# A change to a kernel

A Trainium2 kernel in raw Bass. Each change is traced through the code before it is run; then its result is given, and at the end why.

## The inputs

From the reference program:

~~~python
kernel_name = 'mk_xattn_seq_d2_seqx_r4_e066d5'
~~~

The reference program's inputs, by name, type and shape:

~~~text
x: float32 [8, 256, 512]
ctx_2048: float32 [8, 256, 512]
mask_1x1xSxS2_fc1: float32 [1, 1, 256, 256]
mask_Bx1xSxS2_ff1: float32 [8, 1, 256, 256]
mask_Bx1xSxS2_ff0: float32 [8, 1, 256, 256]
L0_xattn_ln1_s: float32 [512]
L0_xattn_ln1_b: float32 [512]
L0_xattn_w_qkv: float32 [512, 1536]
L0_xattn_b_qkv: float32 [1536]
L0_xattn_w_ao: float32 [512, 512]
L0_xattn_b_ao: float32 [512]
L0_xattn_ln2_s: float32 [512]
L0_xattn_ln2_b: float32 [512]
L0_xattn_w_q: float32 [512, 512]
L0_xattn_b_q: float32 [512]
L0_xattn_w_kv: float32 [512, 1024]
L0_xattn_b_kv: float32 [1024]
L0_xattn_w_co: float32 [512, 512]
L0_xattn_b_co: float32 [512]
L0_xattn_ln3_s: float32 [512]
L0_xattn_ln3_b: float32 [512]
L0_xattn_w1: float32 [512, 2048]
L0_xattn_b1: float32 [2048]
L0_xattn_w2: float32 [2048, 512]
L0_xattn_b2: float32 [512]
L1_xattn_Wq: float32 [512, 512]
L1_xattn_bq: float32 [512]
L1_xattn_Wk: float32 [512, 128]
L1_xattn_bk: float32 [128]
L1_xattn_Wv: float32 [512, 128]
L1_xattn_bv: float32 [128]
L1_xattn_Wo: float32 [512, 512]
L1_xattn_bo: float32 [512]
L1_xattn_gamma: float32 [512]
L1_xattn_beta: float32 [512]
~~~

## The kernel

This version passes the check below. Parts that the changes do not touch are left out, as marked.

~~~python
from collections import namedtuple
from contextlib import ExitStack, contextmanager
import concourse.bass as bass
import numpy as np
from concourse import mybir
F32 = mybir.dt.float32
F32R = mybir.dt.float32r
ALU = mybir.AluOpType
ACT = mybir.ActivationFunctionType
P = 128
BATCHES, TOKENS, D = 8, 256, 512
TOK = TOKENS // P
KT = D // P
# ... lines 14 to 19 stand in the diff
GELU_C, GELU_A = 0.7978845608028654, 0.044715
def at(batch, per, extra=0):
    r, k = batch
    return r * (2 * per) + (k * per + extra)
def wait(eng, sem, value):
    if not isinstance(value, int) or value > 0:
        eng.wait_ge(sem, value)
def passed(eng, sem, value, count):
    wait(eng, sem, value)
    if not isinstance(value, int):
        eng.sem_inc(count, 1)
def nxt(batch):
    return batch[0], batch[1] + 1
def prv(batch):
    return batch[0], batch[1] - 1
# ... lines 35 to 45 left out
def passes(nc, out, stationary, moving, first, last):
    (sh, sl), (mh, ml) = stationary, moving
    nc.tensor.matmul(out, sh, mh, start=first, stop=False)
    nc.tensor.matmul(out, sh, ml, start=False, stop=False)
    return nc.tensor.matmul(out, sl, mh, start=False, stop=last)
def chunks_of(w, high, low, rows, at_col, scale=None):
    n = w.shape[1]
    for k in range(rows // P):
        for c in range(0, n, 512):
# ... lines 55 to 73 stand in the diff
    return vector.rearrange("(a n) -> a n", a=1).broadcast_to([P, n])
def attention_stage(nc, ctx, name, shared, out, *, q_src, weights, biases, norm, mask, mask_kind,
                    enc, heads, kv_heads, first_stage=False):
    x, mean, rstd, stats, ident, banks = (shared[n] for n in ("x", "mean", "rstd", "stats", "ident", "banks"))
# ... lines 78 to 108 stand in the diff
    prob = sb("prob", [P, PROBS, TOK, TOKENS])
    ring = prob[:, :, :, :].rearrange("p s t n -> p s (t n)")
# ... lines 111 to 166 stand in the diff
    block = ctx.enter_context(nc.Block())
# ... lines 168 to 175 stand in the diff
            for b in range(BATCHES):
                sp.dma_start(x[:, TOK * b:TOK * (b + 1), :],
# ... lines 178 to 184 stand in the diff
            src = rows[n] if isinstance(n, int) else rows[bass.ds(n, 1)].rearrange("a p d -> (a p) d")
            sp.dma_start(enc_in[:, :], src).then_inc(s.enc_loaded, 16)
        def load_mask(b):
            n = at(b, 1)
            src = mask[0:1] if mask_kind == "shared" else mask[bass.ds(n, 1)] if not isinstance(n, int) else mask[n:n + 1]
# ... lines 190 to 221 stand in the diff
                load_enc(p, 1)
            for u in order:
                stack(u, p)
        over_batches(sp, step)
    @block.gpsimd
    def _(pool):
        if first_stage:
            nc.gpsimd.memset(ident[:, :], 0.0).then_inc(shared["ident_in"], 1)
            pool.wait_ge(shared["ident_in"], 1)
# ... lines 231 to 246 stand in the diff
            buf = p[1] % mask_bufs
            pool.wait_ge(s.mask_loaded, at(p, 16, 16) if mask_kind != "shared" else 16)
            pool.sem_inc(s.pool_passed, 1)
            a, c = (1.0, -10000.0) if multiply else (0.0, -1.0)
            nc.gpsimd.tensor_scalar(offset[:, buf, :, :], masks[:, buf, :, :], a, c, ALU.subtract,
                                    ALU.mult).then_inc(s.offset_in, 1)
        def bias_x(b):
            wait(pool, s.normed, at(b, TOK, TOK))
            for t in range(TOK):
                tile = x[:, bass.ds(at(b, TOK, t), 1), :] if not isinstance(at(b, 1), int) else x[:, at(b, TOK, t):at(b, TOK, t) + 1, :]
                nc.gpsimd.tensor_tensor(tile, tile, o_bias[:, :].rearrange("p (a d) -> p a d", a=1),
# ... lines 258 to 285 stand in the diff
        act.wait_ge(s.neg_bias, 1)
        def high(j, p):
            u = uses[j]
            bank = proj_bank[j % 2]
            act.wait_ge(s.proj_done, at(p, NP, j + 1))
            if u[0] in ("turn_x", "turn_enc"):
# ... lines 292 to 311 stand in the diff
        def evacuate(u, b):
            act.wait_ge(s.turned, at(b, NU, u + 1))
            if u % QUAD < 2:
# ... lines 315 to 362 stand in the diff
                    src = xn[:, t, :]
                else:
                    pe.wait_ge(s.enc_loaded, at(p, 16 * TOK, 16 * (t + 1)))
# ... lines 366 to 399 stand in the diff
            wait(pe, s.pt_odd if u % 2 else s.pt_even, at(b, NU // 2, u // 2))
            for kt in range(TOK):
                for t in range(TOK):
                    c = kt * TOKENS + t * P
                    ins = nc.tensor.transpose(pt_bank[u % 2][:, c:c + P], prob[:, u % PROBS, t, kt * P:(kt + 1) * P], ident[:, :])
            ins.then_inc(s.turned, 1)
        def times_values(q, b):
            g = q // QPG
            pe.wait_ge(s.pt_even, at(b, NU // 2, 2 * (q + 1)))
            pe.wait_ge(s.pt_odd, at(b, NU // 2, 2 * (q + 1)))
# ... lines 410 to 415 left out
            for kt in range(TOK):
                for i in range(QUAD):
                    u = q * QUAD + i
                    h = head_of(u)
                    if small:
                        c = HD * (1 - q % 2)
                        v = value[:, b[1] % 2, kt, h // REP, c:c + 2 * HD]
                    else:
                        v = value[:, b[1] % 2, kt, h * HD:(h + 1) * HD]
# ... lines 425 to 462 stand in the diff
        if norm:
            if first_stage:
                for i in range(TILES):
                    if i % TOK == 0:
                        dve.wait_ge(s.x_in, 16 * BATCHES)
# ... lines 468 to 479 stand in the diff
        def tile_of(arr, n):
            return arr[:, n:n + 1] if isinstance(n, int) else arr[:, bass.ds(n, 1)]
        def normalise(t, p):
            wait(dve, s.proj_done, at(prv(p), NP, index[("turn_x", 1)] + 1))
            n = at(p, TOK, t)
            src = x[:, n:n + 1, :] if isinstance(n, int) else x[:, bass.ds(n, 1), :]
# ... lines 486 to 488 left out
            else:
                ins = nc.vector.tensor_copy(dst, src)
            ins.then_inc(s.normed, 1)
        def low(j, p):
            u = uses[j]
            bank = proj_bank[j % 2]
# ... lines 495 to 504 stand in the diff
                return
            dve.wait_ge(s.high_done, at(p, NH, highs.index(u) + 1))
            if u[0] in ("turn_x", "turn_enc"):
                c = slice(u[1] * P, (u[1] + 1) * P)
# ... lines 509 to 517 stand in the diff
            ins.then_inc(s.proj_free, 1)
        def add_out(t, b):
            dve.wait_ge(s.out_done, at(b, TOK, t + 1))
# ... lines 521 to 527 stand in the diff
            n = at(b, TOK, t)
            tile = x[:, n, :] if isinstance(n, int) else x[:, bass.ds(n, 1), :]
            st = stats[:, n, :] if isinstance(n, int) else stats[:, bass.ds(n, 1), :]
            nc.vector.bn_stats(st, tile).then_inc(s.stats_done, 1)
# ... lines 532 to 597 stand in the diff
    done = shared["moments_done"]
    for i in range(TILES):
        nc.vector.bn_aggr(moments[:, i, :], stats[:, i, :]).then_inc(done, 1)
    shared["n_moments"] += TILES
    nc.vector.wait_ge(done, shared["n_moments"])
    nc.vector.tensor_copy(mean[:, :], moments[:, :, 0])
    return nc.vector.tensor_scalar(rstd[:, :], moments[:, :, 1], eps, None, ALU.add)
def mlp_stage(nc, ctx, shared, w1, b1, w2, b2, norm):
    x, mean, rstd, stats, ident, banks = (shared[n] for n in ("x", "mean", "rstd", "stats", "ident", "banks"))
    F = w1.shape[1]
    FT = F // P
    PAIRS = FT // 2
    HELD = 4
    def sb(n, shape, dt=F32):
        return ctx.enter_context(nc.sbuf_tensor(f"mlp_{n}", shape, dt))
# ... lines 613 to 615 left out
    xt_hi, xt_lo = sb("xt_hi", [P, KT, TOKENS], F32R), sb("xt_lo", [P, KT, TOKENS], F32R)
    ring = sb("ring", [P, STAGED, 2 * TOKENS])
# ... lines 618 to 621 left out
    hid_bank, out_bank, turn_bank = banks[0:4], [banks[4], banks[7]], banks[5:7]
# ... lines 623 to 627 left out
    chunks = (list(chunks_of(w1, w1_hi, w1_lo, D, 0)) + list(chunks_of(w2, w2_hi, w2_lo, F, 0, 0.5)))
# ... lines 629 to 638 left out
        for dst, src in ((b1_col[:, :], b1.rearrange("(j p) -> p j", p=P)), (b2_row[:, :], row_of(b2, D)),
                         (n_scale[:, :], row_of(norm[0], D)), (n_bias[:, :], row_of(norm[1], D))):
# ... lines 641 to 767 left out
        def normalise(t, p):
            wait(dve, s.turned, at(p, 2))
            n = at(p, TOK, t)
            src = x[:, n:n + 1, :] if isinstance(n, int) else x[:, bass.ds(n, 1), :]
            nc.vector.tensor_scalar(xn[:, t:t + 1, :], src, tile_of(mean, n), tile_of(rstd, n), ALU.subtract,
                                    ALU.mult).then_inc(s.normed, 1)
# ... lines 774 to 801 left out
    scale = ctx.enter_context(nc.sbuf_tensor("last_scale", [P, D], F32))
    bias = ctx.enter_context(nc.sbuf_tensor("last_bias", [P, D], F32))
# ... lines 804 to 841 left out
        before = set(nc.free_semaphores)
# ... lines 843 to 854 left out
def build(nc, a, out):
    with ExitStack() as ctx:
        shared = {"x_dram": a["x"]}
        for n, shape in (("x", [P, TILES, D]), ("mean", [P, TILES]), ("rstd", [P, TILES]),
                         ("stats", [P, TILES, 6]), ("moments", [P, TILES, 2]), ("ident", [P, P])):
            shared[n] = ctx.enter_context(nc.sbuf_tensor(n, shape, F32))
        shared["banks"] = [ctx.enter_context(nc.psum_tensor(f"bank{i}", [P, 512], F32)) for i in range(8)]
        shared["ident_in"] = ctx.enter_context(nc.semaphore("ident_in"))
        shared["moments_done"] = ctx.enter_context(nc.semaphore("moments_done"))
# ... lines 864 to 866 left out
        qkv, bqkv, kv, bkv = L0["w_qkv"], L0["b_qkv"], L0["w_kv"], L0["b_kv"]
# ... lines 868 to 896 left out
    for name, value in inputs.items():
# ... lines 898 to 904 left out
~~~

## The check

Each version is built for the chip and then run in the instruction-level simulator with its race detector on. The run must end, and the outputs must be finite and agree with the reference within bounds. A version can fail by a data race, a semaphore race, a deadlock, NaN or inf, wrong values, a read of memory that it has not written, or a refusal by the build. The simulator fills memory that was never written with NaN and refuses most reads of bytes that still belong to an earlier tile.

## Change 1, to the kernel above

~~~diff
--- before.py
+++ after.py
@@ -14,6 +14,7 @@
 TILES = BATCHES * TOK
 GROUPS = D // P
 QUAD = 4
+ROWS = 32
 PROBS = 4
 STAGED = 4
 BIG = 3.0e38
@@ -55,19 +56,22 @@
             m = min(512, n - c)
             yield (w[k * P:(k + 1) * P, c:c + m], high[:, k, at_col + c:at_col + c + m],
                    low[:, k, at_col + c:at_col + c + m], scale)
-def load_chunks(sp, chunks, ring, s):
-    for n, (src, _, _, _) in enumerate(chunks):
+def load_chunks(sp, chunks, ring, s, start=0, end=None):
+    for n, (src, _, _, _) in list(enumerate(chunks))[start:end]:
         wait(sp, s.w_split, n - STAGED + 1)
         sp.dma_start(ring[:, n % STAGED, 0:src.shape[1]], src).then_inc(s.w_in[n % STAGED], 16)
-def high_chunks(nc, act, chunks, ring, s):
-    for n, (src, high, _, scale) in enumerate(chunks):
+def landed(ring, n, shape):
+    chunk = ring[:, n % STAGED, 0:int(np.prod(shape[1:]))]
+    return chunk if len(shape) == 2 else chunk.rearrange("p (g c) -> p g c", g=shape[1])
+def high_chunks(nc, act, chunks, ring, s, start=0, end=None):
+    for n, (src, high, _, scale) in list(enumerate(chunks))[start:end]:
         act.wait_ge(s.w_in[n % STAGED], 16 * (n // STAGED + 1))
-        nc.scalar.activation(high, ring[:, n % STAGED, 0:src.shape[1]], ACT.Copy,
+        nc.scalar.activation(high, landed(ring, n, high.shape), ACT.Copy,
                              scale=1.0 if scale is None else scale).then_inc(s.w_high, 1)
-def low_chunks(nc, dve, chunks, ring, s):
-    for n, (src, high, low, scale) in enumerate(chunks):
+def low_chunks(nc, dve, chunks, ring, s, start=0, end=None):
+    for n, (src, high, low, scale) in list(enumerate(chunks))[start:end]:
         dve.wait_ge(s.w_high, n + 1)
-        nc.vector.scalar_tensor_tensor(out=low, in0=ring[:, n % STAGED, 0:src.shape[1]],
+        nc.vector.scalar_tensor_tensor(out=low, in0=landed(ring, n, high.shape),
                                        scalar=1.0 if scale is None else scale, in1=high.bitcast(F32),
                                        op0=ALU.mult, op1=ALU.subtract).then_inc(s.w_split, 1)
 def row_of(vector, n):
@@ -78,31 +82,32 @@
     HD = D // heads
     KVD = kv_heads * HD
     REP = heads // kv_heads
-    K = 3 * HD
+    K = 3 * ROWS
     NU = heads
     NQ = NU // QUAD
     PER_GROUP = P // HD
+    CLASSES = P // ROWS
+    HALF = NU // 2
     QPG = PER_GROUP // QUAD
     QS = -1.0 / float(np.sqrt(HD))
     multiply = mask_kind != "added"
     mask_bufs = 1 if mask_kind == "shared" else 2
     small = HD < 32
     LAG = 3
+    TAIL = LAG + 3
     def sb(n, shape, dt=F32):
         return ctx.enter_context(nc.sbuf_tensor(f"{name}_{n}", shape, dt))
     q_w, k_w, v_w, o_w = weights
     q_b, k_b, v_b, o_b = biases
-    KB = KVD // P
-    cols = {"q": 0, "k": D, "v": D + KVD, "o": D + 2 * KVD}
-    NC = 2 * D + 2 * KVD
+    cols = {"q": 0, "k": D, "o": 2 * D, "v": 3 * D}
+    NC = 3 * D + KVD
     w_hi, w_lo = sb("w_hi", [P, KT, NC], F32R), sb("w_lo", [P, KT, NC], F32R)
     xn = sb("xn", [P, TOK, D])
     enc_in = sb("enc_in", [P, D]) if enc is not None else None
     xt_hi, xt_lo = sb("xt_hi", [P, KT, TOKENS], F32R), sb("xt_lo", [P, KT, TOKENS], F32R)
-    part_hi, part_lo = sb("part_hi", [P, 2, 2, TOKENS], F32R), sb("part_lo", [P, 2, 2, TOKENS], F32R)
-    q_stack = sb("q_stack", [K, heads, TOKENS], F32R)
-    k_bufs = 2 if small else 1
-    k_stack = sb("k_stack", [K, k_bufs, kv_heads, TOKENS], F32R)
+    part_slots = 4 if small else 2
+    part_hi, part_lo = (sb(n, [P, part_slots, 2, TOKENS], F32R) for n in ("part_hi", "part_lo"))
+    q_stack, k_stack = (sb(n, [K, D // ROWS, TOKENS], F32R) for n in ("q_stack", "k_stack"))
     value = sb("value", [P, 2, TOK, kv_heads, 3 * HD]) if small else sb("value", [P, 2, TOK, D])
     masks = sb("masks", [P, mask_bufs, TOK, TOKENS])
     offset = sb("offset", [P, mask_bufs, TOK, TOKENS]) if multiply else masks
@@ -111,56 +116,88 @@
     neg_max, sums, inv = (sb(n, [P, PROBS, TOK]) for n in ("neg_max", "sums", "inv"))
     prob_t = sb("prob_t", [P, 2 * QUAD, TOK, TOKENS])
     ctx_hi, ctx_lo = sb("ctx_hi", [P, GROUPS, TOKENS], F32R), sb("ctx_lo", [P, GROUPS, TOKENS], F32R)
-    q_bias, k_bias = sb("q_bias", [P, GROUPS]), sb("k_bias", [P, KB])
+    q_bias, k_bias = sb("q_bias", [P, GROUPS]), sb("k_bias", [P, GROUPS])
     v_bias, o_bias = sb("v_bias", [P, KVD]), sb("o_bias", [P, D])
     if norm:
         n_scale, n_bias = sb("n_scale", [P, D]), sb("n_bias", [P, D])
     score_bank, pt_bank = banks[0:2], banks[2:4]
     ctx_bank, proj_bank = [banks[4], banks[7]], banks[5:7]
+    def out_bank(t):
+        return proj_bank[(out_at + t) % 2][:, :]
     w_in = [ctx.enter_context(nc.semaphore(f"{name}_w_in{i}")) for i in range(STAGED)]
     stacked = {}
     s = semaphores(nc, ctx, name, """
         const_in w_high w_split x_in neg_bias value_zero stats_in std_in rstd_in
         normed scaled affine enc_loaded mask_loaded offset_in
-        proj_done high_done proj_free scores_done masked maxed exp_done inv_done prob_done
+        proj_done high_done proj_free scores_done masked k_bias_zero weight_zero maxed exp_done inv_done prob_done
         turned pt_even pt_odd pv_done ctx_high ctx_split out_done x_biased out_added stats_done
         sp_passed pool_passed dve_passed""", w_in=w_in, stacked=stacked)
-    uses = []
-    if enc is not None:
-        uses += [("turn_enc", 0), ("turn_enc", 1)]
+    if small:
+        table = [("turn_x", 0, 3, 3, None), ("turn_x", 1, 4, 4, None), ("q", 0, 6, 7, 0), ("q", 1, 8, 9, 1),
+                 ("turn_enc", 0, 10, 10, None), ("turn_enc", 1, 12, 12, None), ("k", 0, 17, 19, 2),
+                 ("k", 1, 21, 23, 3), ("v", 0, 24, 25, None), ("v", 1, 26, 27, None)]
+        out_slots, out_at, ctx_slots = (12, 13, 14, 15), 6, (17, 20, 28, 36)
+    elif enc is not None:
+        table = [("turn_x", 0, 3, 3, None), ("turn_x", 1, 4, 4, None), ("q", 0, 5, 6, 0), ("q", 1, 7, 8, 1),
+                 ("turn_enc", 0, 9, 9, None), ("turn_enc", 1, 9, 9, None), ("k", 0, 10, 11, 0),
+                 ("k", 1, 14, 15, 0), ("v", 0, 16, 17, None), ("v", 1, 17, 18, None)]
+        out_slots, out_at, ctx_slots = (11, 12, 12, 13), 7, (14, 15, 17, 20)
     else:
-        uses += [("turn_x", 0), ("turn_x", 1)]
-    uses += [("v", 0)] if small else [("v", 0), ("v", 1)]
-    uses += [("k", 0)] if small else [("k", 0), ("k", 1)]
-    if enc is not None:
-        uses += [("turn_x", 0), ("turn_x", 1)]
-    uses += [("q", 0), ("q", 1)]
+        table = [("turn_x", 0, 3, 3, None), ("turn_x", 1, 4, 4, None), ("k", 0, 5, 6, 0), ("q", 0, 7, 8, 1),
+                 ("k", 1, 12, 13, 0), ("q", 1, 14, 15, 1), ("v", 0, 16, 17, None), ("v", 1, 17, 18, None)]
+        out_slots, out_at, ctx_slots = (9, 10, 11, 12), 4, (13, 14, 16, 20)
+    uses = [u[:2] for u in table]
+    halves = [u[2:4] for u in table]
+    part_slot = {u[:2]: u[4] for u in table if u[4] is not None}
     NP = len(uses)
+    left_at = [u[3] + (0 if "turn" in u[0] else 1) for u in table]
+    assert all(a <= b for a, b in zip(left_at, left_at[1:])) and left_at[-1] <= left_at[0] + NU
     assert NP % 2 == 0
     index = {u: j for j, u in enumerate(uses)}
     highs = [u for u in uses if u[0] != "v"]
     NH = len(highs)
     parts = [u for u in uses if u[0] in "qk"]
+    order = sorted(parts, key=lambda u: (u[1], index[u]))
     stacked.update({u: ctx.enter_context(nc.semaphore(f"{name}_stacked_{u[0]}{u[1]}")) for u in parts})
-    blocks = {u: min(2, KB) if u[0] == "k" else 2 for u in parts}
-    n_dma = {u: 3 * PER_GROUP for u in parts}
-    gap = (NU - 3) / (NP + 1)
-    slot_of = {j: int(3 + (j + 1) * gap) for j in range(NP)}
-    slot_of[NP - 1] = NU + 1
-    SLOTS = NU + LAG + 3
-    def uses_at(t):
-        return [j for j in range(NP) if slot_of[j] == t]
+    N_DMA = 3 * CLASSES
+    N_CONST = 7 if small else 6 if norm else 4
+    def in_slot(t, slot, b, attend, finish):
+        if slot == t and attend:
+            return [b]
+        if slot == t + NU and finish:
+            return [prv(b)]
+        return []
+    def halves_at(t, b, project, finish):
+        late = [(j, half, b) for j in range(NP) for half in range(2) if halves[j][half] == t + NU and finish]
+        return late + [(j, half, nxt(b)) for j in range(NP) for half in range(2) if halves[j][half] == t and project]
+    def evacuated_at(t, b, project, finish):
+        late = [(j, b) for j in range(NP) if left_at[j] == t + NU and finish]
+        return late + [(j, nxt(b)) for j in range(NP) if left_at[j] == t and project]
+    def unit_at(t, lag, b, attend, finish):
+        if t >= lag:
+            return [(t - lag, b)] if attend else []
+        return [(t - lag + NU, prv(b))] if finish else []
     def head_of(u):
         if not small:
             return u
         g, r = divmod(u, PER_GROUP)
         return g * PER_GROUP + 2 * (r % QUAD) + r // QUAD
-    def units_before(u):
-        kind, pair = u
-        return 0 if kind == "k" and small else (pair + 1) * 2 * PER_GROUP
-    chunks = []
-    for key, w, sc in (("v", v_w, None), ("k", k_w, None), ("q", q_w, QS), ("o", o_w, None)):
-        chunks += list(chunks_of(w, w_hi, w_lo, D, cols[key], sc))
+    key_order = list(dict.fromkeys(u[0] for u in uses if u[0] in "qkv")) + ["o"]
+    w_of = {"q": q_w, "k": k_w, "v": v_w, "o": o_w}
+    chunks, chunk_end, chunk_start = [], {}, {}
+    for key in key_order:
+        chunk_start[key] = len(chunks)
+        if small and key == "k":
+            for k in range(KT):
+                views = [part[:, k, D:2 * D].rearrange("p (g c) -> p g c", g=kv_heads) for part in (w_hi, w_lo)]
+                for c in (0, 3 * HD):
+                    chunks.append((k_w[k * P:(k + 1) * P, :], views[0][:, :, c:c + HD], views[1][:, :, c:c + HD], None))
+        else:
+            chunks += list(chunks_of(w_of[key], w_hi, w_lo, D, cols[key], QS if key == "q" else None))
+        chunk_end[key] = len(chunks)
+    split_before = {0: [key_order[0]]}
+    for key, nxt_key in zip(key_order, key_order[1:]):
+        split_before.setdefault(index[(key, 0)], []).append(nxt_key)
     def w_part(key, k, a, b):
         c = cols[key]
         return w_hi[:, k, c + a:c + b], w_lo[:, k, c + a:c + b]
@@ -168,8 +205,15 @@
     @block.sync
     def _(sp):
         small_in = [(q_bias[:, :], q_b.rearrange("(j p) -> p j", p=P)),
-                    (k_bias[:, :], k_b.rearrange("(j p) -> p j", p=P)),
                     (v_bias[:, :], row_of(v_b, KVD)), (o_bias[:, :], row_of(o_b, D))]
+        if small:
+            sp.wait_ge(s.k_bias_zero, 1)
+            for half in range(2):
+                for c in (0, 3 * HD):
+                    small_in.append((k_bias[64 * half + c:64 * half + c + HD, :],
+                                     k_b.rearrange("(j g d) -> g d j", g=2, d=HD)[half]))
+        else:
+            small_in.append((k_bias[:, :], k_b.rearrange("(j p) -> p j", p=P)))
         if norm:
             small_in += [(n_scale[:, :], row_of(norm[0], D)), (n_bias[:, :], row_of(norm[1], D))]
         if first_stage:
@@ -178,7 +222,6 @@
                              shared["x_dram"][b].rearrange("(t p) d -> p t d", p=P)).then_inc(s.x_in, 16)
         for dst, src in small_in:
             sp.dma_start(dst, src, allow_slow_non_contiguous=True).then_inc(s.const_in, 16)
-        load_chunks(sp, chunks, ring, s)
         def load_enc(b, t):
             rows = enc.rearrange("b (t p) d -> (b t) p d", p=P)
             n = at(b, TOK, t)
@@ -190,32 +233,37 @@
             sp.dma_start(masks[:, b[1] % mask_bufs, :, :],
                          src.rearrange("a b (t p) n -> p (a b t) n", p=P)).then_inc(s.mask_loaded, 16)
         def stack(u, p):
-            j, slot = index[u], parts.index(u) % 2
-            passed(sp, s.proj_free, at(p, NP, j + 1), s.sp_passed)
-            before = units_before(u)
-            passed(sp, s.scores_done, at(prv(p), NU, before), s.sp_passed)
-            for r in range(PER_GROUP):
+            passed(sp, s.proj_free, at(p, NP, index[u] + 1), s.sp_passed)
+            passed(sp, s.scores_done, at(prv(p), NU, (u[1] + 1) * HALF), s.sp_passed)
+            stack_of = q_stack if u[0] == "q" else k_stack
+            for r in range(CLASSES):
                 for part in range(3):
                     low = part == (1 if u[0] == "q" else 2)
-                    src = (part_lo if low else part_hi)[r * HD:(r + 1) * HD, slot, 0:blocks[u], :]
-                    if u[0] == "q" or not small:
-                        dst = q_stack if u[0] == "q" else k_stack[:, 0]
-                        h = 2 * PER_GROUP * u[1] + r
-                        dst = dst[part * HD:(part + 1) * HD, h:h + PER_GROUP * (blocks[u] - 1) + 1:PER_GROUP, :]
-                    else:
-                        dst = k_stack[part * HD:(part + 1) * HD, p[1] % 2, r:r + 1, :]
+                    src = (part_lo if low else part_hi)[r * ROWS:(r + 1) * ROWS, part_slot[u], :, :]
+                    g = 2 * CLASSES * u[1] + r
+                    dst = stack_of[part * ROWS:(part + 1) * ROWS, g:g + CLASSES + 1:CLASSES, :]
                     sp.dma_start(dst.bitcast(F32), src.bitcast(F32)).then_inc(s.stacked[u], 16)
         def step(b, attend, project, finish):
             if not project:
                 return
             p = nxt(b)
-            order = parts if small else [("k", 0), ("q", 0), ("k", 1), ("q", 1)]
+            if not attend:
+                load_mask(p)
+                if enc is not None:
+                    load_enc(p, 0)
+                load_chunks(sp, chunks, ring, s, 0, chunk_end[key_order[1]])
+                if enc is not None:
+                    sp.wait_ge(s.proj_done, index[("turn_enc", 0)] + 1)
+                    load_enc(p, 1)
+                load_chunks(sp, chunks, ring, s, chunk_end[key_order[1]], None)
+                for u in order:
+                    stack(u, p)
+                return
             if enc is not None:
                 passed(sp, s.proj_done, at(prv(p), NP, index[("turn_enc", 1)] + 1), s.sp_passed)
                 load_enc(p, 0)
-            if mask_kind != "shared" or not attend:
-                if attend:
-                    passed(sp, s.maxed, at(b, NU, 0), s.sp_passed)
+            if mask_kind != "shared":
+                passed(sp, s.maxed, at(b, NU, 0), s.sp_passed)
                 load_mask(p)
             if enc is not None:
                 passed(sp, s.proj_done, at(p, NP, index[("turn_enc", 0)] + 1), s.sp_passed)
@@ -231,16 +279,18 @@
             nc.gpsimd.affine_select(out=ident[:, :], in_=ident[:, :], compare_op=ALU.not_equal, fill=1.0,
                                     base=0, pattern=[[-1, P]], channel_multiplier=1).then_inc(shared["ident_in"], 1)
         if small:
+            nc.gpsimd.memset(k_bias[:, :], 0.0).then_inc(s.k_bias_zero, 1)
+            nc.gpsimd.memset(w_hi[:, :, D:2 * D].bitcast(F32), 0.0).then_inc(s.weight_zero, 1)
+            nc.gpsimd.memset(w_lo[:, :, D:2 * D].bitcast(F32), 0.0).then_inc(s.weight_zero, 1)
             nc.gpsimd.memset(value[:, :, :, :, :], 0.0).then_inc(s.value_zero, 1)
-        pool.wait_ge(s.const_in, 16 * (6 if norm else 4))
+        pool.wait_ge(s.const_in, 16 * N_CONST)
         nc.gpsimd.tensor_scalar(q_bias[:, :], q_bias[:, :], QS, None, ALU.mult).then_inc(s.neg_bias, 1)
-        def affine(p):
-            if not norm:
-                return
-            for t in range(TOK):
+        def affine(p, i):
+            t = i // 2
+            if i % 2 == 0:
                 pool.wait_ge(s.normed, at(p, TOK, t + 1))
                 nc.gpsimd.tensor_tensor(xn[:, t, :], xn[:, t, :], n_scale[:, :], ALU.mult).then_inc(s.scaled, 1)
-            for t in range(TOK):
+            else:
                 pool.wait_ge(s.scaled, at(p, TOK, t + 1))
                 nc.gpsimd.tensor_tensor(xn[:, t, :], xn[:, t, :], n_bias[:, :], ALU.add).then_inc(s.affine, 1)
         def offsets(p):
@@ -258,28 +308,29 @@
                                         ALU.add).then_inc(s.x_biased, 1)
         def step(b, attend, project, finish):
             p = nxt(b)
-            if not attend:
-                if project:
-                    offsets(p)
-                    affine(p)
-                return
-            for t in range(SLOTS):
-                if 1 <= t <= NU:
-                    u = t - 1
-                    pool.wait_ge(s.inv_done, at(b, NU, u + 1))
+            if not attend and project:
+                if norm:
+                    for i in range(2 * TOK):
+                        affine(p, i)
+                offsets(p)
+            for t in range(NU if attend else 1):
+                for u, ub in unit_at(t, 1, b, attend, finish):
+                    pool.wait_ge(s.inv_done, at(ub, NU, u + 1))
                     pr = prob[:, u % PROBS, :, :]
                     nc.gpsimd.tensor_tensor(pr, pr, inv[:, u % PROBS, :].rearrange("p (t a) -> p t a", a=1)
                                             .broadcast_to([P, TOK, TOKENS]), ALU.mult).then_inc(s.prob_done, 1)
-                if t == 1 and project:
-                    affine(p)
-                if t == 4 and project and mask_kind != "shared":
+                if norm and attend and project and t < 2 * TOK:
+                    affine(p, t)
+                if t == 5 and project and mask_kind != "shared":
                     offsets(p)
-                if t == 6:
+                if t == 8:
                     bias_x(b)
         over_batches(pool, step)
     @block.scalar
     def _(act):
-        high_chunks(nc, act, chunks, ring, s)
+        if small:
+            act.wait_ge(s.weight_zero, 2)
+        high_chunks(nc, act, chunks, ring, s, 0, chunk_end[key_order[0]])
         if norm:
             act.wait_ge(s.stats_in, 1)
             nc.scalar.activation(rstd[:, :], rstd[:, :], ACT.Sqrt).then_inc(s.std_in, 1)
@@ -292,20 +343,12 @@
                 nc.scalar.activation(xt_hi[:, :, u[1] * P:(u[1] + 1) * P], bank[:, :].rearrange("p (k t) -> p k t", k=KT),
                                      ACT.Copy).then_inc(s.high_done, 1)
                 return
-            i = parts.index(u)
-            slot = i % 2
-            if i >= 2:
-                v = parts[i - 2]
-                wait(act, s.stacked[v], at(p, 16 * n_dma[v], 16 * n_dma[v]))
-            else:
-                v = parts[len(parts) - 2 + i] if len(parts) % 2 == 0 else None
-                if v is None:
-                    for v in parts:
-                        wait(act, s.stacked[v], at(prv(p), 16 * n_dma[v], 16 * n_dma[v]))
-                else:
-                    wait(act, s.stacked[v], at(prv(p), 16 * n_dma[v], 16 * n_dma[v]))
+            slot = part_slot[u]
+            same = [v for v in parts if part_slot[v] == slot]
+            v = same[same.index(u) - 1]
+            wait(act, s.stacked[v], at(p if index[v] < index[u] else prv(p), 16 * N_DMA, 16 * N_DMA))
             bias = q_bias if u[0] == "q" else k_bias
-            for m in range(blocks[u]):
+            for m in range(2):
                 ins = nc.scalar.activation(part_hi[:, slot, m, :], bank[:, m * TOKENS:(m + 1) * TOKENS], ACT.Identity,
                                            bias=bias[:, 2 * u[1] + m:2 * u[1] + m + 1])
             ins.then_inc(s.high_done, 1)
@@ -315,48 +358,52 @@
                 wait(act, s.pv_done, at(b, NQ, u // QUAD - 1))
             nc.scalar.activation(prob_t[:, u % (2 * QUAD), :, :].rearrange("p t n -> p (t n)"), pt_bank[u % 2][:, :],
                                  ACT.Copy).then_inc(s.pt_odd if u % 2 else s.pt_even, 1)
+        def exponentials(u, b):
+            act.wait_ge(s.maxed, at(b, NU, u + 1))
+            for h in range(TOK):
+                pr = prob[:, u % PROBS, h, :]
+                ins = nc.scalar.activation(pr, pr, ACT.Exp, bias=neg_max[:, u % PROBS, h:h + 1], scale=-1.0,
+                                           accum_out=sums[:, u % PROBS, h:h + 1])
+            ins.then_inc(s.exp_done, 1)
+        def context_high(g, b):
+            act.wait_ge(s.pv_done, at(b, NQ, (g + 1) * QPG))
+            wait(act, s.out_done, at(b, TOK))
+            nc.scalar.activation(ctx_hi[:, g, :], ctx_bank[g % 2][:, 0:TOKENS], ACT.Copy).then_inc(s.ctx_high, 1)
         def step(b, attend, project, finish):
-            p = nxt(b)
-            if not attend:
-                if project:
-                    for j in range(NP):
-                        if uses[j] in highs:
-                            high(j, p)
+            if not attend and project:
+                for j in range(NP):
+                    for key in split_before.get(j, [])[1 if j == 0 else 0:]:
+                        high_chunks(nc, act, chunks, ring, s, chunk_start[key], chunk_end[key])
+                    if uses[j] in highs:
+                        high(j, nxt(b))
                 return
-            for t in range(SLOTS + 1):
-                if project:
-                    for j in uses_at(t - 1):
-                        if uses[j] in highs:
-                            high(j, p)
-                u = t - LAG
-                if 0 <= u < NU and (not small or u % 2 == 0):
-                    evacuate(u, b)
-                if t < NU:
-                    act.wait_ge(s.maxed, at(b, NU, t + 1))
-                    for h in range(TOK):
-                        pr = prob[:, t % PROBS, h, :]
-                        ins = nc.scalar.activation(pr, pr, ACT.Exp, bias=neg_max[:, t % PROBS, h:h + 1], scale=-1.0,
-                                                   accum_out=sums[:, t % PROBS, h:h + 1])
-                    ins.then_inc(s.exp_done, 1)
-                q = (t - 8) // QUAD if t >= 8 and (t - 8) % QUAD == 0 else None
-                if q is not None and q < NQ and (q + 1) % QPG == 0:
-                    g = q // QPG
-                    act.wait_ge(s.pv_done, at(b, NQ, q + 1))
-                    wait(act, s.out_done, at(b, TOK))
-                    nc.scalar.activation(ctx_hi[:, g, :], ctx_bank[g % 2][:, 0:TOKENS], ACT.Copy).then_inc(s.ctx_high, 1)
+            for t in range(NU if attend else TAIL):
+                for u, ub in unit_at(t, LAG, b, attend, finish):
+                    if not small or u % 2 == 0:
+                        evacuate(u, ub)
+                if attend:
+                    exponentials(t, b)
+                for j, p in evacuated_at(t, b, project, finish and attend):
+                    if uses[j] in highs:
+                        high(j, p)
+                for g in range(GROUPS):
+                    for gb in in_slot(t, ctx_slots[g], b, attend, finish):
+                        context_high(g, gb)
         over_batches(act, step)
     @block.tensor
     def _(pe):
-        pe.wait_ge(s.w_split, len(chunks))
         if first_stage:
             pe.wait_ge(shared["ident_in"], 2)
-        def project_use(j, p):
+        def project_use(j, half, p):
             u = uses[j]
             bank = proj_bank[j % 2]
-            wait(pe, s.proj_free, at(p, NP, j - 1))
-            if j < 2:
-                wait(pe, s.out_added, at(prv(p), TOK, j + 1 - TOK))
+            if half == 0:
+                wait(pe, s.proj_free, at(p, NP, j - 1))
+                if out_at <= j < out_at + TOK:
+                    wait(pe, s.out_added, at(prv(prv(p)), TOK, j - out_at + 1))
             if u[0] in ("turn_x", "turn_enc"):
+                if half == 1:
+                    return
                 t = u[1]
                 if u[0] == "turn_x":
                     pe.wait_ge(s.affine if norm else s.normed, at(p, TOK, t + 1))
@@ -366,34 +413,36 @@
                     src = enc_in[:, :]
                 for k in range(KT):
                     ins = nc.tensor.transpose(bank[:, k * P:(k + 1) * P], src[:, k * P:(k + 1) * P], ident[:, :])
-            elif u[0] == "v":
-                pe.wait_ge(s.proj_free, at(p, NP, j if small or u[1] == 0 else j - 1))
-                for t in (range(TOK) if small else [u[1]]):
-                    for k in range(KT):
-                        rows = xt_hi[:, k, t * P:(t + 1) * P], xt_lo[:, k, t * P:(t + 1) * P]
-                        c = t * KVD if small else 0
-                        ins = passes(nc, bank[:, c:c + KVD], rows, w_part("v", k, 0, KVD), k == 0, k == KT - 1)
+                ins.then_inc(s.proj_done, 1)
+                return
+            if half == 0:
+                turned = index[("turn_enc" if enc is not None and u[0] in "kv" else "turn_x", 1)]
+                pe.wait_ge(s.proj_free, at(p, NP, turned + 1))
+                if isinstance(p[0], int) and p == (0, 0):
+                    pe.wait_ge(s.w_split, chunk_end[u[0]])
+            if u[0] == "v":
+                for k in range(half * KT // 2, (half + 1) * KT // 2):
+                    rows = xt_hi[:, k, u[1] * P:(u[1] + 1) * P], xt_lo[:, k, u[1] * P:(u[1] + 1) * P]
+                    ins = passes(nc, bank[:, 0:KVD], rows, w_part("v", k, 0, KVD), k == 0, k == KT - 1)
             else:
-                if u[0] == "q" and u[1] == 0:
-                    pe.wait_ge(s.proj_free, at(p, NP, index[("turn_x", 1)] + 1))
-                for m in range(blocks[u]):
-                    c = (2 * u[1] + m) * P
-                    for k in range(KT):
-                        ins = passes(nc, bank[:, m * TOKENS:(m + 1) * TOKENS], w_part(u[0], k, c, c + P),
-                                     (xt_hi[:, k, :], xt_lo[:, k, :]), k == 0, k == KT - 1)
-            ins.then_inc(s.proj_done, 1)
+                c = (2 * u[1] + half) * P
+                for k in range(KT):
+                    ins = passes(nc, bank[:, half * TOKENS:(half + 1) * TOKENS], w_part(u[0], k, c, c + P),
+                                 (xt_hi[:, k, :], xt_lo[:, k, :]), k == 0, k == KT - 1)
+            if half == 1:
+                ins.then_inc(s.proj_done, 1)
         def scores(u, b):
             h = head_of(u)
             wait(pe, s.masked if multiply else s.maxed, at(b, NU, u - 1))
-            if u % (2 * PER_GROUP) == 0:
-                pair = u // (2 * PER_GROUP)
-                v = ("q", pair)
-                pe.wait_ge(s.stacked[v], at(b, 16 * n_dma[v], 16 * n_dma[v]))
-                v = ("k", 0 if small else pair)
-                pe.wait_ge(s.stacked[v], at(b, 16 * n_dma[v], 16 * n_dma[v]))
+            if u % HALF == 0:
+                for key in "qk":
+                    pe.wait_ge(s.stacked[(key, u // HALF)], at(b, 16 * N_DMA, 16 * N_DMA))
+            q_group = h * HD // ROWS
+            k_group = h // REP * 2 + h % 2 if small else h
             for t in range(TOK):
-                ins = nc.tensor.matmul(score_bank[u % 2][:, t * TOKENS:(t + 1) * TOKENS], q_stack[:, h, t * P:(t + 1) * P],
-                                       k_stack[:, b[1] % k_bufs, h // REP, :], start=True, stop=True)
+                ins = nc.tensor.matmul(score_bank[u % 2][:, t * TOKENS:(t + 1) * TOKENS],
+                                       q_stack[:, q_group, t * P:(t + 1) * P], k_stack[:, k_group, :],
+                                       start=True, stop=True)
             ins.then_inc(s.scores_done, 1)
         def turn(u, b):
             pe.wait_ge(s.prob_done, at(b, NU, u + 1))
@@ -425,38 +474,44 @@
                     ins = nc.tensor.matmul(ctx_bank[g % 2][32 * i:32 * i + 32, 0:TOKENS], v, prob_t[:, u % (2 * QUAD), kt, :],
                                            start=first and kt == 0, stop=last and kt == TOK - 1)
             ins.then_inc(s.pv_done, 1)
-        def project_out(t, b, last_projected, projected_between):
-            if t == 0:
-                pe.wait_ge(s.ctx_split, at(b, GROUPS, GROUPS))
-            wait(pe, s.proj_free, at(last_projected, NP, NP + t - 1))
-            if not projected_between:
-                wait(pe, s.out_added, at(b, TOK, t + 1 - TOK))
-            for k in range(KT):
+        def project_out(t, half, b, p, projecting):
+            if half == 0:
+                if t == 0:
+                    pe.wait_ge(s.ctx_split, at(b, GROUPS, GROUPS))
+                    if not projecting:
+                        pe.wait_ge(s.proj_free, NP * BATCHES)
+                if projecting:
+                    pe.wait_ge(s.proj_free, at(p, NP, out_at - 1 + t))
+                else:
+                    wait(pe, s.out_added, at(b, TOK, t + 1 - TOK))
+            for k in range(half * KT // 2, (half + 1) * KT // 2):
                 rows = ctx_hi[:, k, t * P:(t + 1) * P], ctx_lo[:, k, t * P:(t + 1) * P]
-                ins = passes(nc, proj_bank[t][:, :], rows, w_part("o", k, 0, D), k == 0, k == KT - 1)
-            ins.then_inc(s.out_done, 1)
+                ins = passes(nc, out_bank(t), rows, w_part("o", k, 0, D), k == 0, k == KT - 1)
+            if half == 1:
+                ins.then_inc(s.out_done, 1)
         def step(b, attend, project, finish):
-            p = nxt(b)
+            if not attend and project:
+                for j in range(NP):
+                    for half in range(2):
+                        project_use(j, half, nxt(b))
+                pe.wait_ge(s.w_split, len(chunks))
+                return
+            for t in range(NU if attend else TAIL):
+                if attend:
+                    scores(t, b)
+                for u, ub in unit_at(t, LAG, b, attend, finish):
+                    turn(u, ub)
+                for q in range(NQ):
+                    for qb in in_slot(t, LAG + QUAD * (q + 1), b, attend, finish):
+                        times_values(q, qb)
+                for i, slot in enumerate(out_slots):
+                    if slot == t and finish and attend:
+                        project_out(i // 2, i % 2, prv(b), nxt(b), project)
+                for j, half, p in halves_at(t, b, project, finish and attend):
+                    project_use(j, half, p)
             if not attend:
-                if project:
-                    for j in range(NP):
-                        project_use(j, p)
-                if finish:
-                    for t in range(TOK):
-                        project_out(t, prv(b), prv(b), False)
-                return
-            for t in range(SLOTS):
-                if t < NU:
-                    scores(t, b)
-                if 0 <= t - LAG < NU:
-                    turn(t - LAG, b)
-                if t >= 7 and (t - 7) % QUAD == 0 and (t - 7) // QUAD < NQ:
-                    times_values((t - 7) // QUAD, b)
-                if finish and t in (1, 2):
-                    project_out(t - 1, prv(b), b, True)
-                if project:
-                    for j in uses_at(t):
-                        project_use(j, p)
+                for i in range(2 * TOK):
+                    project_out(i // 2, i % 2, prv(b), None, False)
         over_batches(pe, step)
     @block.vector
     def _(dve):
@@ -468,12 +523,12 @@
                     nc.vector.bn_stats(stats[:, i, :], x[:, i, :]).then_inc(s.stats_done, 1)
                 dve.wait_ge(s.stats_done, TILES)
             aggregate(nc, shared, 1e-5).then_inc(s.stats_in, 1)
-        low_chunks(nc, dve, chunks, ring, s)
+        low_chunks(nc, dve, chunks, ring, s, 0, chunk_end[key_order[0]])
         if norm:
             dve.wait_ge(s.std_in, 1)
             nc.vector.reciprocal(rstd[:, :], rstd[:, :]).then_inc(s.rstd_in, 1)
             dve.wait_ge(s.rstd_in, 1)
-        dve.wait_ge(s.const_in, 16 * (6 if norm else 4))
+        dve.wait_ge(s.const_in, 16 * N_CONST)
         dve.wait_ge(s.neg_bias, 1)
         if small:
             dve.wait_ge(s.value_zero, 1)
@@ -495,10 +550,9 @@
             if u[0] == "v":
                 dve.wait_ge(s.proj_done, at(p, NP, j + 1))
                 if small:
-                    for t in range(TOK):
-                        ins = nc.vector.tensor_tensor(value[:, p[1] % 2, t, :, HD:2 * HD],
-                                                      bank[:, t * KVD:(t + 1) * KVD].rearrange("p (h d) -> p h d", d=HD),
-                                                      v_bias[:, :].rearrange("p (h d) -> p h d", d=HD), ALU.add)
+                    ins = nc.vector.tensor_tensor(value[:, p[1] % 2, u[1], :, HD:2 * HD],
+                                                  bank[:, 0:KVD].rearrange("p (h d) -> p h d", d=HD),
+                                                  v_bias[:, :].rearrange("p (h d) -> p h d", d=HD), ALU.add)
                 else:
                     ins = nc.vector.tensor_tensor(value[:, p[1] % 2, u[1], :], bank[:, :], v_bias[:, :], ALU.add)
                 ins.then_inc(s.proj_free, 1)
@@ -509,9 +563,9 @@
                 nc.vector.tensor_tensor(xt_lo[:, :, c], bank[:, :].rearrange("p (k t) -> p k t", k=KT),
                                         xt_hi[:, :, c].bitcast(F32), ALU.subtract).then_inc(s.proj_free, 1)
                 return
-            slot = parts.index(u) % 2
+            slot = part_slot[u]
             bias = q_bias if u[0] == "q" else k_bias
-            for m in range(blocks[u]):
+            for m in range(2):
                 ins = nc.vector.scalar_tensor_tensor(out=part_lo[:, slot, m, :], in0=bank[:, m * TOKENS:(m + 1) * TOKENS],
                                                      scalar=bias[:, 2 * u[1] + m:2 * u[1] + m + 1],
                                                      in1=part_hi[:, slot, m, :].bitcast(F32), op0=ALU.add, op1=ALU.subtract)
@@ -521,7 +575,7 @@
             dve.wait_ge(s.x_biased, at(b, TOK, t + 1))
             n = at(b, TOK, t)
             tile = x[:, n:n + 1, :] if isinstance(n, int) else x[:, bass.ds(n, 1), :]
-            nc.vector.tensor_tensor(tile, proj_bank[t][:, :].rearrange("p (a d) -> p a d", a=1), tile,
+            nc.vector.tensor_tensor(tile, out_bank(t).rearrange("p (a d) -> p a d", a=1), tile,
                                     ALU.add).then_inc(s.out_added, 1)
         def take_stats(t, b):
             dve.wait_ge(s.out_added, at(b, TOK, t + 1))
@@ -532,66 +586,71 @@
         def reciprocals(u, b):
             dve.wait_ge(s.exp_done, at(b, NU, u + 1))
             nc.vector.reciprocal(inv[:, u % PROBS, :], sums[:, u % PROBS, :]).then_inc(s.inv_done, 1)
+        def mask_and_max(t, b):
+            buf = b[1] % mask_bufs
+            if multiply:
+                dve.wait_ge(s.masked, at(b, NU, t + 1))
+            dve.sem_inc(s.dve_passed, 1)
+            for h in range(TOK):
+                src = prob[:, t % PROBS, h, :] if multiply else score_bank[t % 2][:, h * TOKENS:(h + 1) * TOKENS]
+                ins = nc.vector.tensor_tensor_reduce(out=prob[:, t % PROBS, h, :], in0=src, in1=offset[:, buf, h, :],
+                                                     scale=1.0, scalar=BIG, op0=ALU.add, op1=ALU.min,
+                                                     accum_out=neg_max[:, t % PROBS, h:h + 1])
+            ins.then_inc(s.maxed, 1)
+        def evacuate(u, b):
+            dve.wait_ge(s.turned, at(b, NU, u + 1))
+            if u % QUAD < 2:
+                wait(dve, s.pv_done, at(b, NQ, u // QUAD - 1))
+            nc.vector.tensor_copy(prob_t[:, u % (2 * QUAD), :, :].rearrange("p t n -> p (t n)"),
+                                  pt_bank[1][:, :]).then_inc(s.pt_odd, 1)
+        def context_low(g, b):
+            dve.wait_ge(s.ctx_high, at(b, GROUPS, g + 1))
+            nc.vector.tensor_tensor(ctx_lo[:, g, :], ctx_bank[g % 2][:, 0:TOKENS], ctx_hi[:, g, :].bitcast(F32),
+                                    ALU.subtract).then_inc(s.ctx_split, 1)
         def step(b, attend, project, finish):
-            p = nxt(b)
-            if not attend:
-                if project:
-                    for t in range(TOK):
-                        normalise(t, p)
-                    for j in range(NP):
-                        low(j, p)
-                if finish:
-                    for t in range(TOK):
-                        add_out(t, prv(b))
-                    for t in range(TOK):
-                        take_stats(t, prv(b))
+            if not attend and project:
+                for t in range(TOK):
+                    normalise(t, nxt(b))
+                for j in range(NP):
+                    for key in split_before.get(j, [])[1 if j == 0 else 0:]:
+                        low_chunks(nc, dve, chunks, ring, s, chunk_start[key], chunk_end[key])
+                    low(j, nxt(b))
                 return
-            for t in range(SLOTS + 1):
-                buf = b[1] % mask_bufs
-                if t < NU:
+            for t in range(NU if attend else TAIL):
+                if attend:
                     dve.wait_ge(s.scores_done, at(b, NU, t + 1))
                     wait(dve, s.turned, at(b, NU, t + 1 - PROBS))
                     if t == 0:
                         dve.wait_ge(s.offset_in, 1 if mask_kind == "shared" else at(b, 1, 1))
                     if multiply:
                         nc.vector.tensor_tensor(prob[:, t % PROBS, :, :].rearrange("p t n -> p (t n)"), score_bank[t % 2][:, :],
-                                                masks[:, buf, :, :].rearrange("p t n -> p (t n)"), ALU.mult).then_inc(s.masked, 1)
-                if multiply and 1 <= t <= NU:
-                    reciprocals(t - 1, b)
-                if t < NU:
-                    if multiply:
-                        dve.wait_ge(s.masked, at(b, NU, t + 1))
-                    dve.sem_inc(s.dve_passed, 1)
-                    for h in range(TOK):
-                        src = prob[:, t % PROBS, h, :] if multiply else score_bank[t % 2][:, h * TOKENS:(h + 1) * TOKENS]
-                        ins = nc.vector.tensor_tensor_reduce(out=prob[:, t % PROBS, h, :], in0=src, in1=offset[:, buf, h, :],
-                                                             scale=1.0, scalar=BIG, op0=ALU.add, op1=ALU.min,
-                                                             accum_out=neg_max[:, t % PROBS, h:h + 1])
-                    ins.then_inc(s.maxed, 1)
-                if not multiply and 1 <= t <= NU:
-                    reciprocals(t - 1, b)
-                u = t - LAG
-                if small and 0 <= u < NU and u % 2 == 1:
-                    dve.wait_ge(s.turned, at(b, NU, u + 1))
-                    if u % QUAD < 2:
-                        wait(dve, s.pv_done, at(b, NQ, u // QUAD - 1))
-                    nc.vector.tensor_copy(prob_t[:, u % (2 * QUAD), :, :].rearrange("p t n -> p (t n)"),
-                                          pt_bank[1][:, :]).then_inc(s.pt_odd, 1)
-                if project and t < TOK:
-                    normalise(t, p)
-                if finish and t in (2, 3):
-                    add_out(t - 2, prv(b))
-                if finish and t in (3, 4):
-                    take_stats(t - 3, prv(b))
-                if project:
-                    for j in uses_at(t - 1):
-                        low(j, p)
-                q = (t - 8) // QUAD if t >= 8 and (t - 8) % QUAD == 0 else None
-                if q is not None and q < NQ and (q + 1) % QPG == 0:
-                    g = q // QPG
-                    dve.wait_ge(s.ctx_high, at(b, GROUPS, g + 1))
-                    nc.vector.tensor_tensor(ctx_lo[:, g, :], ctx_bank[g % 2][:, 0:TOKENS], ctx_hi[:, g, :].bitcast(F32),
-                                            ALU.subtract).then_inc(s.ctx_split, 1)
+                                                masks[:, b[1] % mask_bufs, :, :].rearrange("p t n -> p (t n)"),
+                                                ALU.mult).then_inc(s.masked, 1)
+                for u, ub in unit_at(t, 1, b, attend, finish):
+                    reciprocals(u, ub)
+                if attend:
+                    mask_and_max(t, b)
+                for u, ub in unit_at(t, LAG, b, attend, finish):
+                    if small and u % 2 == 1:
+                        evacuate(u, ub)
+                if project and attend and t < TOK:
+                    normalise(t, nxt(b))
+                if finish and attend:
+                    for i in range(TOK):
+                        if t == out_slots[2 * i + 1] + 1:
+                            add_out(i, prv(b))
+                        if t == out_slots[2 * i + 1] + 2:
+                            take_stats(i, prv(b))
+                for j, p in evacuated_at(t, b, project, finish and attend):
+                    low(j, p)
+                for g in range(GROUPS):
+                    for gb in in_slot(t, ctx_slots[g], b, attend, finish):
+                        context_low(g, gb)
+            if not attend:
+                for t in range(TOK):
+                    add_out(t, prv(b))
+                for t in range(TOK):
+                    take_stats(t, prv(b))
         over_batches(dve, step)
 def aggregate(nc, shared, eps):
     stats, moments, mean, rstd = (shared[n] for n in ("stats", "moments", "mean", "rstd"))
~~~

### Trace

1. Hunks in order.
- `ROWS = 32`.
- Chunk helpers take start/end, and `landed` reshapes a ring slot.
- Setup: `K = 96`, weight columns q 0, k 512, o 1024, v 1536. `q_stack` and `k_stack` become [96,16,256], `part_slots` is 4 or 2, and there are new slot tables, `out_bank`, and semaphores `k_bias_zero` and `weight_zero`.
- SP: a split `k_bias` load, chunks interleaved with encoder loads, and 12 stack DMAs per use.
- Pool: memsets, an affine step per slot, bias at slot 8.
- ACT, PE and DVE: work past slot NU moves into the next batch, and projections and outputs are split in halves.

2. Is the padded K layout right? The shapes used by `3 * HD` and `g=kv_heads` fit HD=16, 8 kv heads, KVD=128. The view of 512 columns gives 64 per kv head, filled at 0:16 and 48:64. Group 2g holds K in rows 0..15 and group 2g+1 in rows 16..31. Head h sits in q group h//2, at row 0 if even and 16 if odd. `k_group = h // REP * 2 + h % 2` picks the match, and the other 16 rows are zero. For head 5: q group 2 upper, k group 3 upper. Right.

3. Who writes the zeros? Pool memsets the K range of `w_hi` and `w_lo`, and ACT has `act.wait_ge(s.weight_zero, 2)` before any split. DVE writes `w_lo` only after `w_high`. `k_bias` is zeroed before SP's four [16,4] loads through `k_bias_zero`. Rows 64*half+c agree with `(j g d)`. All bytes are written before use.

4. Does `N_CONST` count the loads? Small without norm: 3+4=7. Other stages: 4 or 6. Small with norm would issue 9 against a wait of 112, which would be a real fault. The build call is left out. The existing `tensor_copy(dst, src)` arm shows that some stage runs without norm, and the small table demands an encoder. This stays a residual risk.

5. Stack DMA. g = 8*pair + r, slice g:g+5:4 gives g and g+4, matching blocks m=0 and 1 at rows 32r. 4 classes times 3 parts = 12 = `N_DMA`. High/low placement (q low part 1, k low part 2) gives hi·hi, lo·hi, hi·lo. The overwrite waits for `scores_done` at (pair+1)*HALF, and the first half of the units uses only groups 0..7 in both tables. Ordered.

6. Space. Small stage: w 53248, parts 16384, stacks 32768, xt 8192, xn 4096, enc 2048, value 6144, masks and offset up to 8192, prob 8192, prob_t 16384, ctx 8192, biases about 2.7 KB, shared 33920. That is about 200 KB, or 204.5 KB with norm, under about 212,800. Growth is 4096 bytes. The full-head stage does not grow.

7. Prologue deadlock? Small order is q,k,v,o, chunk ends 4,12,16,20. SP loads 0..11, and chunk 11 needs w_split 8. DVE splits q first and k at j=2, before low(2). SP then waits for turn_enc0, loads row tile 1, and chunks 12..15 need at most 12. Chunks 16..19 need at most 16, met at j=6. In the larger encoder stage, high(k0) waits for stacked q0. SP reaches it after the o loads need w_split 12, and v is split before high(6). In the self stage high(k1) at j=4 needs stacked k0, and v was split at j=3. No cycle. `prob` is first written by DVE after its own last ring read.

8. Are the projection banks safe against the output? Small: out 0 in proj_bank[0] at slots 12,13 waits for count 5, so j=4 is freed. Out 1 in bank 1 at 14,15 waits for 6, so turn_enc1 (slot 12) is freed. k0 at 17 waits for out_added 1 (slot 14), k1 for 2 (slot 16). Encoder, wide: out_at 7 puts out 0 in bank 1 at 11,12 after count 6. Out 1 in bank 0 at 12,13 needs count 7, which DVE supplies at slot 12, after `scores(12)` and `turn(9)` were already issued. k1 at 14 and v0 at 16 wait for adds of slots 13 and 14. Self: counts 3 and 4, adds at 11 and 13, k1 at 12, q1 at 14. No bank is overwritten early.

9. Could accumulation flags be spoiled by the halves? A V group spans two slots, but between them only other banks are written. For q/k the second `start=True` clears bits after the first region's sum is complete. The Trainium skill's PSUM page says only bits are cleared, never data, so the first half survives.

10. Batch crossing. Wide encoder: v0 16,17 and v1 17,18 run at slots 0..2 of the next step and leave at 2 and 3. turn_x0 at slot 3 needs v0 freed, turn_x1 at 4 needs v1. The assertion reads 19 <= 3+16. `halves_at` puts late work first. In step (0,0) finish is false, but the prologue did every use. In the last attended step project is false while late work still runs.

11. Is `value` visible to `times_values`? Lines 410 to 415 are left out. From printed lines, V lands by DVE slot 3, and scores(5) waits for a slot 4 `maxed` or `masked` on the same FIFO engine. times_values comes at slot 7. When projecting, turn_x1 also waits on all prior proj_free. The other buffer serves the previous batch's tail at slot 3.

12. Context banks. Wide: pv at 7,11,15,19, evacuations 14,15,17,20 or 13,14,16,20. Bank 0 is reused at 15 after 14 or 13, bank 1 at 19 after 15 or 14. Small: evacuations 17,20,28,36, reuse at 23 and 31. `context_high` for g=0 waits for out_done, issued by slot 13, 12 or 15, earlier every time. The drain has TAIL=6, covering pv at 3 and context at 4. The last output waits for ctx_split, proj_free NP*BATCHES and prior adds.

13. prob_t and part reuse. evacuate(0) waits NQ*b-1, so the older quad is consumed; u=4 waits NQ*b. Part slots: wide encoder slot 0 cycles q0,k0,k1, each waiting for its predecessor's full 192. q1 waits on itself one batch back. SP's order q0,k0,q1,k1 meets that without a cycle. DVE's part_lo follows `high_done`.

14. Pool: affine i=3 at slot 3 needs inv of unit 2, and PE needs it at slot 4. Offsets at slot 5 wait for the mask, itself loaded after the older batch's maxed. bias_x follows normed. Closed.

15. Weighing: no printed line yields a fault. The riskiest new access is the K projection reading padded weight columns, closed by `act.wait_ge(s.weight_zero, 2)` and the per-key `w_split` wait. The constant count of a normed small stage and the unseen `over_batches` are what is left. The forecast is that the version passes.

Verdict before the run: it passes the check (chance of passing: 77 in 100).

### Result

The version passed the check.

## Why change 1 passed

A near version failed with a data race:

~~~text
PsumBankConflict: PSUM bank conflict (core 0): DVE READ(bank6) and the earlier PE WRITE(bank6) both use PSUM bank 6, partitions 0-31, and nothing orders them: the earlier instruction is PE instruction #410 and engine DVE is only synchronized with PE instructions through #402.
Prior Instruction I-1885 :  PE Matmult out=[dt.float32@bank6_set+384:[[512, 128], [1, 128]]] in=[dt.float32@ident_set:[[128, 128], [1, 128]], dt.float32@self_xn_set+896:[[1024, 128], [1, 128]]] start_tensor_calc=True stop_tensor_calc=True is_transpose=True tile_size=(128, 128) tile_position=(0, 0)  update:S[self_proj_done]++1
[cut]
~~~

From that version to this one:

~~~diff
--- before.py
+++ after.py
@@ -141,9 +141,9 @@
         table = [("turn_x", 0, 3, 3, None), ("turn_x", 1, 4, 4, None), ("q", 0, 5, 6, 0), ("q", 1, 7, 8, 1),
                  ("turn_enc", 0, 9, 9, None), ("turn_enc", 1, 9, 9, None), ("k", 0, 10, 11, 0),
-                 ("k", 1, 14, 15, 0), ("v", 0, 16, 17, None), ("v", 1, 18, 19, None)]
+                 ("k", 1, 14, 15, 0), ("v", 0, 16, 17, None), ("v", 1, 17, 18, None)]
         out_slots, out_at, ctx_slots = (11, 12, 12, 13), 7, (14, 15, 17, 20)
     else:
         table = [("turn_x", 0, 3, 3, None), ("turn_x", 1, 4, 4, None), ("k", 0, 5, 6, 0), ("q", 0, 7, 8, 1),
-                 ("k", 1, 12, 13, 0), ("q", 1, 14, 15, 1), ("v", 0, 16, 17, None), ("v", 1, 18, 19, None)]
+                 ("k", 1, 12, 13, 0), ("q", 1, 14, 15, 1), ("v", 0, 16, 17, None), ("v", 1, 17, 18, None)]
         out_slots, out_at, ctx_slots = (9, 10, 11, 12), 4, (13, 14, 16, 20)
     uses = [u[:2] for u in table]
@@ -151,4 +151,6 @@
     part_slot = {u[:2]: u[4] for u in table if u[4] is not None}
     NP = len(uses)
+    left_at = [u[3] + (0 if "turn" in u[0] else 1) for u in table]
+    assert all(a <= b for a, b in zip(left_at, left_at[1:])) and left_at[-1] <= left_at[0] + NU
     assert NP % 2 == 0
     index = {u: j for j, u in enumerate(uses)}
@@ -170,7 +172,6 @@
         return late + [(j, half, nxt(b)) for j in range(NP) for half in range(2) if halves[j][half] == t and project]
     def evacuated_at(t, b, project, finish):
-        slots = [halves[j][1] + (0 if "turn" in uses[j][0] else 1) for j in range(NP)]
-        late = [(j, b) for j in range(NP) if slots[j] == t + NU and finish]
-        return late + [(j, nxt(b)) for j in range(NP) if slots[j] == t and project]
+        late = [(j, b) for j in range(NP) if left_at[j] == t + NU and finish]
+        return late + [(j, nxt(b)) for j in range(NP) if left_at[j] == t and project]
     def unit_at(t, lag, b, attend, finish):
         if t >= lag:
~~~

The easiest place to break was the batch crossing in the self stage. `proj_free` is a bare count, so PE's `wait(pe, s.proj_free, at(p, NP, j - 1))` identifies a freed bank only if DVE frees uses in table order.

Here v1 has halves 17,18, so `left_at` is 19 and it leaves at slot 3 of the next step. `evacuated_at` lists late work first, so v1 is freed before the new turn_x0, also at slot 3. At slot 4, turn_x1 waits for `at(p, NP, 0)`, which is 8 for each earlier batch, and v1's release is now the one that completes that count. The assertion requires sorted `left_at` and 19 <= 3 + 16.

The near version had v1 at 18,19 and evacuated it at 20, slot 4. DVE freed turn_x0 at slot 3 first. That increment completed the count meant for v1, and PE started turn_x1 in bank 6 while DVE's V read of bank 6 was still to come. The message fits: the PE write is a transpose from `self_xn_set+896`, which is t=1, k=3, into `bank6_set+384`. It does not name the DVE instruction; v1's read is likely. The counting rule comes from the code. The PSUM page and the message agree that an unordered pair by two different engines in one bank and quadrant is a conflict.

The trace in hindsight. Step 10 decided it: it has v1 leaving at slot 3, "turn_x1 at 4 needs v1", and the bound 19 <= 3+16. It credits `halves_at` with putting late work first but omits the matching DVE order in `evacuated_at`, and it does not mention the sorted half of the assertion.

Step 11 is false in "scores(5) waits for a slot 4 `maxed` or `masked`". The wait is at(b, NU, 4), met by unit 3 in slot 3, before `low` in that slot. scores(6) waits for slot 4, and `times_values` at slot 7 still follows it.

Steps 4, 10 and 11 touch left-out lines. The pass settles the doubt over a normed small stage and over `over_batches` for this build in the simulator; the chip was not run.

To carry over. When work of one batch is moved into the next and a bare count hands a bank back, check that the consumer engine's release order across the wrap equals the order the waits assume, for the last old use against the first new ones.
